# A change to a kernel

A Trainium2 kernel in raw Bass. Each change is traced through the code before it is run; then its result is given, and at the end why.

## The inputs

From the reference program:

~~~python
kernel_name = 'mk_xattn_ffn_d1_seqx_r8_f7d8eb'
~~~

The reference program's inputs, by name, type and shape:

~~~text
x: float32 [32, 56, 128]
ctx_1024: float32 [32, 1500, 128]
mask_BxSxS2_bf1: bool [32, 56, 1500]
L0_xattn_Wk: float32 [128, 128]
L0_xattn_bk: float32 [128]
L0_xattn_Wq: float32 [128, 128]
L0_xattn_bq: float32 [128]
L0_xattn_Wv: float32 [128, 128]
L0_xattn_bv: float32 [128]
L0_xattn_Wo: float32 [128, 128]
L0_xattn_bo: float32 [128]
L0_ffn_gate_w: float32 [128, 8]
L0_ffn_gate_b: float32 [8]
L0_ffn_w1: float32 [8, 128, 512]
L0_ffn_b1: float32 [8, 512]
L0_ffn_w2: float32 [8, 512, 128]
L0_ffn_b2: float32 [8, 128]
~~~

## The kernel

This version passes the check below. Parts that the changes do not touch are left out, as marked.

~~~python
from contextlib import ExitStack
import numpy as np
import concourse.bass as bass
from concourse import mybir
B, S, S2, D = 32, 56, 1500, 128
H, HD = 16, 8
E, FF, TOP_K = 8, 512, 2
CAP = int(1.25 * B * S / E)
SLOT_TILES, SLOT_TILE = 3, 96
SLOTS = SLOT_TILE * SLOT_TILES
PAD = 64
PAIRS = B // 2
GP = 2
GROUPS = PAIRS // GP
GT = GP * 2 * PAD
UNITS = 2 * PAIRS
KEYS = S + 1
HP = H // 2
HALF = H // 2
VW = 2 * (HD + 1)
# ... lines 21 to 25 left out
FAR = 8192.0
GONE = -1.0e30
CHUNKS = [(n, 4) for n in range(0, PAIRS, 4)]
KQ = 4
# ... lines 30 to 35 stand in the diff
    for g in range(FIRST, LAST):
        for kind, t in (("norm", g + 2), ("y", g - 1), ("moe", g - 2), ("qk", g + 2), ("v", g + 1)):
            if 0 <= t < GROUPS:
# ... lines 39 to 48 left out
def wait(eng, sem, value):
    if value <= 0:
        return
# ... lines 52 to 58 stand in the diff
    with ExitStack() as stack:
        def sb(name, shape, dt=f32):
            return stack.enter_context(nc.sbuf_tensor(name, shape, dt))
        def sem(name):
            return stack.enter_context(nc.semaphore(name))
        def dram(name, shape, dt=f32):
            return nc.dram_tensor(name, shape, dt, kind="Internal").ap()
        slots_d = dram("slots_d", (E * SLOTS, REC))
# ... lines 67 to 94 stand in the diff
        x2 = sb("x2", [128, PAIRS, D])
        ctxT = sb("ctxT", [128, B, 2, PAD])
        m8 = sb("m8", [128, PAIRS, S], u8)
        mc = sb("mc", [128, PAIRS, S], bf16)
        some = sb("some", [128, PAIRS], bf16)
        bias = sb("bias", [128, PAIRS, PAD], bf16)
        rows_kept = sb("rows_kept", [1, 1])
        all_gone = sb("all_gone", [1, 1], i32)
        key_sum = sb("key_sum", [128, D])
# ... lines 104 to 111 stand in the diff
        keys = sb("keys", [128, GT])
        head_keys = [sb(f"head_keys{i}", [128, HALF, GT]) for i in range(2)]
        vals = [sb(f"vals{i}", [128, 2 * GP, HP, VW]) for i in range(2)]
        row_max = sb("row_max", [128, GP, H])
        probs = [sb(f"probs{p}", [128, H, PAD]) for p in range(GP)]
# ... lines 117 to 119 left out
        yT = sb("yT", [128, GT])
        stat2, mv2 = sb("stat2", [128, GP, 6]), sb("mv2", [128, GP, 2])
        ve2, rs2, nb2 = (sb(n, [128, GP]) for n in ("ve2", "rs2", "nb2"))
# ... lines 123 to 127 left out
        onehot = sb("onehot", [128, TOP_K, GP, E])
        shares = sb("shares", [128, TOP_K, GP, E])
        taken = sb("taken", [128, GP, E], bf16)
        earlier = sb("earlier", [128, E], bf16)
        over = sb("over", [128, GP, E])
# ... lines 133 to 146 left out
        bank = [stack.enter_context(nc.psum_tensor(f"bank{i}", [128, 512], f32)) for i in range(8)]
        score_b, probT_b, ring_b = bank[0:2], bank[2:4], bank[5:7]
        av_p = bank[4][:, 0:HP * VW]
        post_p = bank[7][:, 0:GT]
# ... lines 151 to 173 stand in the diff
            sem(n) for n in ("x2_d", "stat2_d", "mv2_d", "ve2_d", "rs2_d", "nb2_d", "xn2_d"))
        top_d, route, gap_d, ratio_d, taken_d, earlier_d, place, slot_d, rec_d, token_d = (
            sem(n) for n in ("top_d", "route", "gap_d", "ratio_d", "taken_d", "earlier_d", "place", "slot_d", "rec_d",
                             "token_d"))
        disp_out = [sem(f"disp_out{i}") for i in range(RECS)]
        w1_in, w2_in = sem("w1_in"), sem("w2_in")
# ... lines 180 to 191 left out
        def ring(kind, t):
            return ring_b[RING[kind, t] % 2]
        def filled(kind, t):
            return RING[kind, t] + 1
        def posted(kind, t):
# ... lines 197 to 206 stand in the diff
            for k in range(TOP_K):
                sp.dma_start(choice_v[:, k], chosen[:, 0]).then_inc(choices_cleared, 16)
            sp.dma_start(b1_s[:], b1).then_inc(wb_in, 16)
            sp.dma_start(b2_s[:], b2.partition_broadcast(128).rearrange("p (e d) -> p e d", e=E)).then_inc(wb_in, 16)
            sp.dma_start(w1_s[:], w1v).then_inc(w1_in, 16)
            sp.dma_start(w2_s[:], w2v).then_inc(w2_in, 16)
# ... lines 213 to 228 left out
            sp.wait_ge(slots_cleared, 16)
        @block.gpsimd
        def _(pool):
            gp = nc.gpsimd
            gp.memset(ident[:], 0.0).then_inc(const_step, 1)
            gp.memset(minus_half[:], -0.5).then_inc(const_step, 1)
# ... lines 235 to 258 stand in the diff
                with pool.If(flag > 0):
                    gp.memset(key_sum[:], 0.0).then_inc(slow_step, 1)
                    quarters = ctx.rearrange("b (w c k) d -> (b w) c k d", w=KQ, k=KCH)
                    with pool.Fori(0, N_KCH) as c:
                        pool.wait_ge(slow_step, c * KCH + 1)
                        pool.dma_start(keys_c[:], quarters[:, c]).then_inc(slow_dma, 16)
                        pool.wait_ge(slow_dma, c * 16 + 16)
                        hold(pool, passed["pool"])
                        with pool.Fori(0, KCH) as k:
                            pool.wait_ge(slow_step, c * KCH + k + 1)
                            gp.tensor_tensor(key_sum[:], key_sum[:], keys_c[:, k, :], add).then_inc(slow_step, 1)
                    pool.wait_ge(slow_step, N_KCH * KCH + 1)
                    pool.dma_start(sums_d, key_sum[:]).then_inc(slow_dma, 16)
                    pool.wait_ge(slow_dma, 16 * N_KCH + 16)
                    pool.dma_start(quarter[:], sums_d.rearrange("(b w) d -> b w d", w=KQ)).then_inc(slow_dma, 16)
                    pool.wait_ge(slow_dma, 16 * N_KCH + 32)
                    for w in range(KQ):
                        gp.tensor_tensor(mean[:], mean[:], quarter[:, w, :], add).then_inc(slow_step, 1)
                        pool.wait_ge(slow_step, N_KCH * KCH + 2 + w)
                    gp.tensor_scalar(mean[:], mean[:], 1.0 / S2, None, mult).then_inc(slow_step, 1)
# ... lines 279 to 290 stand in the diff
                    pool.wait_ge(xn2_d, GP * (t + 1))
                    pool.wait_ge(rec_d, 2 * (t + 1))
# ... lines 293 to 297 left out
                for k in range(TOP_K):
                    gp.indirect_dma_start(
                        out=slots_d, out_offset=bass.IndirectOffsetOnAxis(ap=slot_i[t % 2][:, k, p:p + 1], axis=0),
# ... lines 301 to 306 stand in the diff
                    gp.tensor_copy(rec[t % RECS][:, :, TOKEN], token[:, GP * t:GP * (t + 1)]).then_inc(token_d, 1)
# ... lines 308 to 314 stand in the diff
                    scatter(g - 3, 1)
                    if g - 3 < GROUPS - 1:
                        pool.wait_ge(post_d, posted("rank", g - 3))
# ... lines 318 to 333 stand in the diff
                    gp.memset(zeros[:, :, TOKEN], FAR).then_inc(empties_done, 1)
            def send(e, i):
                if e == 0:
                    pool.wait_ge(choices_cleared, 16 * TOP_K)
# ... lines 338 to 345 left out
                send(e, e % 2)
        @block.scalar
# ... lines 348 to 365 stand in the diff
            def empty_qk(t):
                if t == 0:
                    act.wait_ge(bqs_done, 1)
                    act.wait_ge(keys_clear, 1)
                act.wait_ge(ring_d, filled("qk", t))
                wait(act, score_d, 4 * (t - 1))
                sc.activation(queries[t % 2][:], ring("qk", t)[:, 0:GT], ACT.Identity, bias=bqs[:], scale=SCALE)
# ... lines 373 to 379 stand in the diff
                act.wait_ge(ring_d, filled("v", t))
                wait(act, av_d, GP * (t - 1))
                for j in range(2):
                    half = slice(PAD * j, PAD * (j + 1))
                    last = sc.activation(vals[t % 2][half, :, :, (HD + 1) * j:(HD + 1) * j + HD],
                                         ring("v", t)[half, :].rearrange("k (b h two d) -> k b h two d", b=2 * GP,
                                                                         two=2, d=HD)[:, :, :, j, :], ACT.Copy)
                last.then_inc(ring_ev, 1)
# ... lines 388 to 396 stand in the diff
                sc.activation(xn2T[:], ring("moe", t)[:, 0:GT], ACT.Copy).then_inc(ring_ev, 1)
            def exponential(u):
# ... lines 399 to 401 left out
                heads = probs[u // 2 % GP][:, HALF * (u % 2):HALF * (u % 2 + 1), 0:KEYS]
# ... lines 403 to 412 left out
            def records(t):
                act.wait_ge(nb2_d, t + 1)
                wait(act, disp_out[t % RECS], 16 * TOP_K * GP * (t // RECS))
                for p in range(GP):
                    sc.activation(rec[t % RECS][:, p, 0:D], x2[:, GP * t + p, :], ACT.Identity, bias=nb2[:, p:p + 1],
                                  scale=rs2[:, p:p + 1]).then_inc(xn2_d, 1)
            normalise(0)
            for g in range(FIRST, LAST):
                attn = 0 <= g < GROUPS
                if attn:
                    evacuate(4 * g)
# ... lines 424 to 431 stand in the diff
                    empty_y(g - 1)
                exponential(4 * g + 2)
                if 0 <= g - 3 < GROUPS:
# ... lines 435 to 438 left out
                    evacuate(4 * g + 2)
                exponential(4 * g + 3)
# ... lines 441 to 447 stand in the diff
                    exponential(0)
                if 0 <= g + 1 < GROUPS:
# ... lines 450 to 455 stand in the diff
            def expert(e, i):
                act.wait_ge(xgT_d, e + 1)
                sc.activation(xgT[i][:], bank[4 + i][:, 0:SLOTS], ACT.Copy).then_inc(xgT_ev, 1)
# ... lines 459 to 462 left out
            for e in range(E):
                expert(e, e % 2)
# ... lines 465 to 536 stand in the diff
                p, i = u // 2 % GP, u % 2
                heads = score_b[i][:].rearrange("q (h k) -> q h k", k=PAD)[:, :, 0:KEYS]
                rows = row_max[:, p, HALF * i:HALF * (i + 1)]
                dve.wait_ge(score_d, u + 1)
                ve.reduce_max(rows, heads, X).then_inc(max_d, 1)
                wait(dve, probT_d, u - 3)
# ... lines 543 to 545 left out
            def divide(n):
# ... lines 547 to 552 left out
                ve.tensor_tensor(y[:, p, :].rearrange("q (h d) -> q h d", d=HD), heads[:, :, 0:HD],
                                 rden[:, p, :].unsqueeze(2).broadcast_to([128, H, HD]), mult).then_inc(y_d, 1)
            def residual(t):
                if t == 0:
                    dve.wait_ge(xbo_d, 1)
                dve.wait_ge(post_d, posted("wo", t))
                tiles = x2[:, GP * t:GP * (t + 1), :].rearrange("q p d -> q (p d)")
# ... lines 560 to 566 stand in the diff
                wait(dve, xn2_d, GP * t)
                ve.scalar_tensor_tensor(nb2[:], mv2[:, :, 0], -1.0, rs2[:], mult, mult).then_inc(nb2_d, 1)
            def per_tile(ap):
                return ap.unsqueeze(2).broadcast_to([128, GP, E])
            def choose(t):
                dve.wait_ge(post_d, posted("gate", t))
                hold(dve, passed["dve"])
                for p in range(GP):
                    ve.max(top[:, p, :], gate_p[:, E * p:E * (p + 1)]).then_inc(top_d, 1)
                dve.wait_ge(top_d, GP * (t + 1))
                hold(dve, passed["dve"])
                for p in range(GP):
                    last = ve.max_index(top_i[:, p, :], top[:, p, :], gate_p[:, E * p:E * (p + 1)])
                last.then_inc(post_read, 1)
# ... lines 581 to 587 stand in the diff
                ve.tensor_tensor(rec[t % RECS][:, :, LOWER], top_i[:, :, 0], top_i[:, :, 1], ALU.min).then_inc(rec_d, 1)
                dve.wait_ge(route, 4 * t + 1)
                wait(dve, earlier_d, GP * t + 1)
                ve.tensor_tensor(taken[:], onehot[:, 0], onehot[:, 1], add).then_inc(taken_d, 1)
            def weigh(t):
# ... lines 593 to 602 left out
                ve.tensor_tensor(rec[t % RECS][:, :, WEIGHT:WEIGHT + E], shares[:, 0], shares[:, 1], add)\
                    .then_inc(rec_d, 1)
# ... lines 605 to 611 stand in the diff
                dve.wait_ge(post_read, posted("rank", t))
                ve.tensor_tensor(slot_k[:], onehot[:], slot_e[:].unsqueeze(1).broadcast_to([128, TOP_K, GP, E]), mult)\
                    .then_inc(place, 1)
                dve.wait_ge(place, 3 * t + 3)
                if t >= 2:
                    dve.wait_ge(disp_out[(t - 2) % RECS], 16 * TOP_K * GP * ((t - 2) // RECS + 1))
                with nc.allow_low_precision(reason="slots are whole numbers, summed in float32"):
                    ve.reduce_sum(slot_i[t % 2][:], slot_k[:], X).then_inc(slot_d, 1)
            for g in range(FIRST, LAST):
# ... lines 621 to 624 left out
                if 0 <= g - 1 < GROUPS:
                    divide(GP * (g - 1) + 1)
# ... lines 627 to 645 stand in the diff
                for f in (1, 3):
                    dve.wait_ge(up_d, FC * e + f + 1)
                    ve.tensor_scalar(hid[i][:, f, :], bank[f][:, 0:SLOTS], b1_s[:, e, f:f + 1], 0.0, add, ALU.max)\
                        .then_inc(hid_v, 1)
                dve.wait_ge(xg_in[e], 16)
                wait(dve, comb_out[i], 16 * SLOT_TILES * (e // 2))
# ... lines 652 to 671 left out
            for c, (n, size) in enumerate(CHUNKS):
                dve.wait_ge(upper_in[c], 16)
                dve.wait_ge(lower_add, c + 1)
                tiles = x2[:, n:n + size, :]
                ve.tensor_tensor(tiles, tiles, chosen[:, 1, n:n + size, :], add).then_inc(out_d, 1)
        @block.tensor
        def _(pe):
            mm, tr = nc.tensor.matmul, nc.tensor.transpose
            def take_ring(kind, t):
                wait(pe, ring_ev, RING[kind, t] - 1)
            def take_post(kind, t):
                wait(pe, post_read, POST[kind, t])
            def transposes(to, tiles):
# ... lines 685 to 709 stand in the diff
                    last = mm(ring("v", t)[:, D * b:D * (b + 1)],
                              ctxT[:, 2 * GP * t + b].rearrange("c j k -> c (j k)"),
                              wvo_s[:, 0:D], start=True, stop=True)
                last.then_inc(ring_d, 1)
            def scores(u):
                if not 0 <= u < UNITS:
                    return
                n, i, t = u // 2, u % 2, u // 4
# ... lines 718 to 728 stand in the diff
                    first = 128 * (n % GP) + PAD * j
                    last = mm(heads[PAD * j:PAD * (j + 1)], queries[t % 2][lanes, first:first + PAD],
                              head_keys[t % 2][lanes, :, first:first + KEYS], start=False, stop=True,
                              skip_group_check=True)
                last.then_inc(score_d, 1)
# ... lines 734 to 765 left out
            def output(t):
                pe.wait_ge(ring_ev, filled("y", t))
                take_post("wo", t)
                for p in range(GP):
                    last = mm(post_p[:, 128 * p:128 * (p + 1)], yT[:, 128 * p:128 * (p + 1)], wvo_s[:, D:2 * D],
                              start=True, stop=True)
                last.then_inc(post_d, 1)
# ... lines 773 to 799 stand in the diff
                if 0 <= g - 1 < GROUPS:
# ... lines 801 to 817 left out
                if attn:
# ... lines 819 to 834 stand in the diff
                if 0 <= g - 2 < GROUPS:
# ... lines 836 to 838 left out
            def transpose_slots(e, i):
                pe.wait_ge(xg_in[e], 16)
                wait(pe, xgT_ev, e - 1)
                for t in range(SLOT_TILES):
                    last = tr(bank[4 + i][:, SLOT_TILE * t:SLOT_TILE * (t + 1)], xg[:, e, t, 0:D],
                              ident[0:SLOT_TILE, 0:SLOT_TILE])
                last.then_inc(xgT_d, 1)
            def expert(e, i):
# ... lines 847 to 858 left out
                wait(pe, obias_d, e - 1)
                for f in range(FC):
                    pe.wait_ge(hid_v if f % 2 else hid_a, 2 * e + 1 + f // 2)
                    for t in range(SLOT_TILES):
                        last = mm(bank[6 + i][0:SLOT_TILE, D * t:D * (t + 1)],
# ... lines 864 to 869 stand in the diff
def kernel(x, ctx_1024, mask_BxSxS2_bf1, L0_xattn_Wk, L0_xattn_bk, L0_xattn_Wq, L0_xattn_bq, L0_xattn_Wv,
           L0_xattn_bv, L0_xattn_Wo, L0_xattn_bo, L0_ffn_gate_w, L0_ffn_gate_b, L0_ffn_w1, L0_ffn_b1,
# ... lines 872 to 874 left out
    def by_pair(a):
        a = np.asarray(a)
        padded = np.zeros((B, PAD, a.shape[2]), a.dtype)
        padded[:, 0:S] = a
        return padded.reshape(PAIRS, 2, PAD, a.shape[2]).transpose(1, 2, 0, 3).reshape(2 * PAD, PAIRS, a.shape[2])
# ... lines 880 to 894 stand in the diff
    }
# ... lines 896 to 905 left out
~~~

## The check

Each version is built for the chip and then run in the instruction-level simulator with its race detector on. The run must end, and the outputs must be finite and agree with the reference within bounds. A version can fail by a data race, a semaphore race, a deadlock, NaN or inf, wrong values, a read of memory that it has not written, or a refusal by the build. The simulator fills memory that was never written with NaN and refuses most reads of bytes that still belong to an earlier tile.

## Change 1, to the kernel above

~~~diff
--- before.py
+++ after.py
@@ -30,6 +30,14 @@
 KCH = 25
 N_KCH = S2 // KQ // KCH
 FIRST, LAST = -2, GROUPS + 4
+WARM_START, WARM_KEYS, WARM_SLOTS = 12, 6, 30
+CB_BEFORE, CB_VALID, CB_CAUSAL, CB_BASE, CB_ONE = 128, 256, 384, 384 + S, 384 + S + GP * E
+CB = CB_ONE + 128
+CF_LAST, CF_EXPERT, CF_TOKEN = HALF, HALF + E, HALF + 2 * E
+CF = CF_TOKEN + PAIRS
+WQK = 2 * D + 3
+WVO_GATE, WVO_GB, WVO_BO = 2 * D, 2 * D + E, 2 * D + E + GP * E
+WVO = WVO_BO + D
 SCALE = float(1.0 / np.sqrt(np.float32(HD)))
 def ring_order():
     uses = []
@@ -52,7 +60,7 @@
     eng.wait_ge(sem, value)
 def hold(eng, passed):
     eng.sem_inc(passed, 1)
-def build(nc, x, ctx_t, ctx, mask, wqk, bqk, wvo, bvg, bo, gb, w1, b1, w2, b2, out):
+def build(nc, x, ctx_t, ctx, mask, wqk, wvo, consts_b, consts_f, w1, b1, w2, b2, out):
     f32, bf16, i32, u8 = mybir.dt.float32, mybir.dt.bfloat16, mybir.dt.int32, mybir.dt.uint8
     ALU, ACT, X = mybir.AluOpType, mybir.ActivationFunctionType, mybir.AxisListType.X
     add, sub, mult = ALU.add, ALU.subtract, ALU.mult
@@ -67,28 +75,19 @@
         choice_d = dram("choice_d", (N_DST, D))
         sums_d = dram("sums_d", (KQ * B, D))
         ident = sb("ident", [128, 128])
-        ident_b = sb("ident_b", [128, 128], bf16)
-        causal = sb("causal", [128, S], bf16)
-        before = sb("before", [128, 128], bf16)
-        valid = sb("valid", [128, 128], bf16)
-        one_row, one_row_b = sb("one_row", [1, 128]), sb("one_row_b", [1, 128], bf16)
-        base_row = sb("base_row", [1, GP, E], bf16)
-        head_of = sb("head_of", [128, HALF])
-        slot_base_i = sb("slot_base_i", [128, E], i32)
-        last_slot = sb("last_slot", [128, E])
-        expert_i = sb("expert_i", [128, E], i32)
-        expert_no = sb("expert_no", [128, E])
-        token_i = sb("token_i", [128, PAIRS], i32)
-        token = sb("token", [128, PAIRS])
-        row_ok, row_far = sb("row_ok", [128, 1]), sb("row_far", [128, 1])
-        minus_half = sb("minus_half", [128, PAIRS])
-        wqk_s = sb("wqk_s", [128, 2, D])
-        bqk_s = sb("bqk_s", [128, 2])
+        warm = sb("warm", [128, 512], bf16)
+        cb = sb("cb", [128, CB], bf16)
+        cf = sb("cf", [128, CF])
+        ident_b, before, valid = cb[:, 0:128], cb[:, CB_BEFORE:CB_BEFORE + 128], cb[:, CB_VALID:CB_VALID + 128]
+        causal, base_row, one_row_b = cb[:, CB_CAUSAL:CB_CAUSAL + S], cb[0:1, CB_BASE:CB_BASE + GP * E], cb[0:1, CB_ONE:CB]
+        head_of, last_slot = cf[:, 0:HALF], cf[:, CF_LAST:CF_LAST + E]
+        expert_no, token = cf[:, CF_EXPERT:CF_EXPERT + E], cf[:, CF_TOKEN:CF]
+        minus_half = sb("minus_half", [128, GP])
+        one_row = sb("one_row", [1, 128])
+        wqk_s = sb("wqk_s", [128, WQK])
         bqs = sb("bqs", [128, 1])
-        wvo_s = sb("wvo_s", [128, 2 * D + E])
-        bv_s = sb("bv_s", [128, 1])
-        bo_s = sb("bo_s", [128, D])
-        gb_s = sb("gb_s", [1, GP * E])
+        wvo_s = sb("wvo_s", [128, WVO])
+        bo_s = wvo_s[:, WVO_BO:WVO]
         b1_s = sb("b1_s", [128, E, FC])
         b2_s = sb("b2_s", [128, E, D])
         xs = sb("xs", [128, PAIRS, D])
@@ -104,8 +103,8 @@
         keys_c = sb("keys_c", [128, KCH, D])
         quarter = sb("quarter", [B, KQ, D])
         mean = sb("mean", [B, D])
-        stat1, mv1 = sb("stat1", [128, PAIRS, 6]), sb("mv1", [128, PAIRS, 2])
-        ve1, rs1, nb1 = (sb(n, [128, PAIRS]) for n in ("ve1", "rs1", "nb1"))
+        stat1, mv1 = sb("stat1", [128, GP, 6]), sb("mv1", [128, GP, 2])
+        ve1, rs1, nb1 = (sb(n, [128, GP]) for n in ("ve1", "rs1", "nb1"))
         xn = sb("xn", [128, GP, D])
         xnT = sb("xnT", [128, GT])
         queries = [sb(f"queries{i}", [128, GT]) for i in range(2)]
@@ -151,23 +150,23 @@
         gate_p = bank[7][:, GT:GT + GP * E]
         rank_p = bank[7][:, GT + GP * E:GT + 2 * GP * E]
         early_p = bank[4]
-        x0_in, x_in, wqk_in, ctx0_in, ctx_in, mask_in, bo_in, wvo_in, wb_in = (
-            sem(n) for n in ("x0_in", "x_in", "wqk_in", "ctx0_in", "ctx_in", "mask_in", "bo_in", "wvo_in", "wb_in"))
+        x_in = [sem(f"x_in{i}") for i in range(3)]
+        wqk_in, ctx0_in, ctx_in, mask_in, wvo_in, wb_in, consts_in = (
+            sem(n) for n in ("wqk_in", "ctx0_in", "ctx_in", "mask_in", "wvo_in", "wb_in", "consts_in"))
         mean_done, meanT_d, meanT_ev, slow_dma, slow_step = (
             sem(n) for n in ("mean_done", "meanT_d", "meanT_ev", "slow_dma", "slow_step"))
         slots_cleared, choices_cleared, zeros_done, empties_done = (
             sem(n) for n in ("slots_cleared", "choices_cleared", "zeros_done", "empties_done"))
         passed = {n: sem(f"passed_{n}") for n in ("dve", "pool")}
-        const_step, const_done, bias_step, bias_done, probs_clear, vals_clear, early_clear = (
-            sem(n) for n in ("const_step", "const_done", "bias_step", "bias_done", "probs_clear", "vals_clear",
-                             "early_clear"))
-        ident_done, vconst, heads_done, keys_clear = (
-            sem(n) for n in ("ident_done", "vconst", "heads_done", "keys_clear"))
+        const_step, warm_done, one_done, bias_step, bias_done, bias_late, probs_clear, vals_clear = (
+            sem(n) for n in ("const_step", "warm_done", "one_done", "bias_step", "bias_done", "bias_late", "probs_clear",
+                             "vals_clear"))
+        ident_done, keys_clear = sem("ident_done"), sem("keys_clear")
         kept_done, flag_step, flag_done, bqs_done = (sem(n) for n in ("kept_done", "flag_step", "flag_done", "bqs_done"))
         stat1_d, mv1_d, ve1_d, rs1_d, nb1_d, xn_d, xbo_d = (
             sem(n) for n in ("stat1_d", "mv1_d", "ve1_d", "rs1_d", "nb1_d", "xn_d", "xbo_d"))
         ring_d, ring_ev, post_d, post_read = (sem(n) for n in ("ring_d", "ring_ev", "post_d", "post_read"))
-        head_keys_d = sem("head_keys_d")
+        head_keys_d, first_keys_d = sem("head_keys_d"), sem("first_keys_d")
         score_d, max_d, sub_d, exp_d = (sem(n) for n in ("score_d", "max_d", "sub_d", "exp_d"))
         probT_d, probT_ev, av_d, rden_d, y_d = (sem(n) for n in ("probT_d", "probT_ev", "av_d", "rden_d", "y_d"))
         x2_d, stat2_d, mv2_d, ve2_d, rs2_d, nb2_d, xn2_d = (
@@ -197,10 +196,10 @@
             return POST[kind, t] + 1
         @block.sync
         def _(sp):
-            sp.dma_start(xs[:, 0:GP, :], x[:, 0:GP, :]).then_inc(x0_in, 16)
+            sp.dma_start(xs[:, 0:GP, :], x[:, 0:GP, :]).then_inc(x_in[0], 16)
             sp.dma_start(ctxT[:, 0:2 * GP], ctx_t[:, 0:2 * GP]).then_inc(ctx0_in, 16)
-            sp.dma_start(m8[:], mask).then_inc(mask_in, 16)
-            sp.dma_start(xs[:, GP:, :], x[:, GP:, :]).then_inc(x_in, 16)
+            sp.dma_start(xs[:, GP:2 * GP, :], x[:, GP:2 * GP, :]).then_inc(x_in[1], 16)
+            sp.dma_start(xs[:, 2 * GP:, :], x[:, 2 * GP:, :]).then_inc(x_in[2], 16)
             sp.dma_start(ctxT[:, 2 * GP:], ctx_t[:, 2 * GP:]).then_inc(ctx_in, 16)
             sp.wait_ge(empties_done, 2)
             sp.dma_start(slots_d.rearrange("(p a) r -> p a r", p=128), zeros[:]).then_inc(slots_cleared, 16)
@@ -235,24 +234,15 @@
             pool.wait_ge(const_step, 2)
             gp.affine_select(out=ident[:], in_=ident[:], compare_op=ALU.not_equal, fill=1.0, base=0,
                              pattern=[[-1, 128]], channel_multiplier=1).then_inc(ident_done, 1)
-            gp.memset(causal[:], 1.0).then_inc(const_step, 1)
-            pool.wait_ge(const_step, 3)
-            for j in range(2):
-                gp.affine_select(out=causal[PAD * j:PAD * (j + 1)], in_=causal[PAD * j:PAD * (j + 1)],
-                                 compare_op=ALU.is_ge, fill=0.0, base=0, pattern=[[-1, S]],
-                                 channel_multiplier=1).then_inc(const_step, 1)
-                pool.wait_ge(const_step, 4 + j)
-            pool.wait_ge(ve1_d, 1)
-            gp.tensor_tensor(rs1[:, 0:GP], ve1[:, 0:GP], minus_half[:, 0:GP], ALU.pow).then_inc(rs1_d, 1)
-            gp.memset(before[:], 1.0).then_inc(const_step, 1)
-            pool.wait_ge(const_step, 6)
-            gp.affine_select(out=before[:], in_=before[:], compare_op=ALU.is_ge, fill=0.0, base=-1,
-                             pattern=[[1, 128]], channel_multiplier=-1).then_inc(const_step, 1)
-            gp.iota(slot_base_i[:], [[SLOTS, E]], base=0, channel_multiplier=0).then_inc(const_step, 1)
-            gp.iota(expert_i[:], [[1, E]], base=0, channel_multiplier=0).then_inc(const_step, 1)
-            gp.iota(token_i[:], [[1, PAIRS]], base=0, channel_multiplier=PAIRS).then_inc(const_step, 1)
             gp.memset(mean[:], 0.0).then_inc(const_step, 1)
             gp.memset(earlier[:], 0.0).then_inc(earlier_d, 1)
+            gp.memset(vals[0][:], 0.0).then_inc(vals_clear, 1)
+            def power1(t):
+                pool.wait_ge(ve1_d, t + 1)
+                wait(pool, xn_d, GP * t)
+                gp.tensor_tensor(rs1[:], ve1[:], minus_half[:], ALU.pow).then_inc(rs1_d, 1)
+            power1(0)
+            gp.memset(vals[1][:], 0.0).then_inc(vals_clear, 1)
             def means():
                 pool.wait_ge(flag_done, 1)
                 flag = pool.value_load(all_gone[0:1, 0:1], min_val=0, max_val=1)
@@ -279,12 +269,14 @@
                     pool.wait_ge(slow_step, N_KCH * KCH + 2 + KQ)
                 pool.sem_inc(mean_done, 1)
             def mask_keys(t):
-                if t == 0:
-                    pool.wait_ge(heads_done, 1)
                 pool.wait_ge(ring_ev, filled("qk", t))
                 wait(pool, score_d, 4 * (t - 1))
-                gp.tensor_tensor(head_keys[t % 2][:], keys[:].unsqueeze(1).broadcast_to([128, HALF, GT]),
-                                 head_of[:].unsqueeze(2).broadcast_to([128, HALF, GT]), mult)\
+                if t == 0:
+                    pool.wait_ge(consts_in, 32)
+                cols = slice(128 if t == 0 else 0, GT)
+                size = cols.stop - cols.start
+                gp.tensor_tensor(head_keys[t % 2][:, :, cols], keys[:, cols].unsqueeze(1).broadcast_to([128, HALF, size]),
+                                 head_of.unsqueeze(2).broadcast_to([128, HALF, size]), mult)\
                     .then_inc(head_keys_d, 1)
             def scatter(t, p):
                 if p == 0:
@@ -301,6 +293,10 @@
                         in_=rec[t % RECS][:, p, :], in_offset=None, bounds_check=E * SLOTS - 1,
                         oob_is_err=False).then_inc(disp_out[t % RECS], 16)
             for g in range(FIRST, LAST):
+                if g == -2:
+                    means()
+                if 0 <= g + 3 < GROUPS:
+                    power1(g + 3)
                 if 0 <= g - 3 < GROUPS:
                     t = g - 3
                     wait(pool, disp_out[t % RECS], 16 * TOP_K * GP * (t // RECS))
@@ -308,7 +304,7 @@
                     scatter(t, 0)
                 if 0 <= g - 1 < GROUPS:
                     pool.wait_ge(ve2_d, g)
-                    gp.tensor_tensor(rs2[:], ve2[:], minus_half[:, 0:GP], ALU.pow).then_inc(rs2_d, 1)
+                    gp.tensor_tensor(rs2[:], ve2[:], minus_half[:], ALU.pow).then_inc(rs2_d, 1)
                 if 0 <= g + 2 < GROUPS:
                     mask_keys(g + 2)
                 if 0 <= g - 3 < GROUPS:
@@ -318,16 +314,13 @@
                         for p in range(GP):
                             pool.wait_ge(earlier_d, GP * (g - 3) + p + 1)
                             gp.tensor_tensor(earlier[:], earlier[:], taken[:, p, :], add).then_inc(earlier_d, 1)
-                if g == -2:
-                    pool.wait_ge(ve1_d, 2)
-                    gp.tensor_tensor(rs1[:, GP:], ve1[:, GP:], minus_half[:, GP:], ALU.pow).then_inc(rs1_d, 1)
-                    means()
                 if g == -1:
-                    pool.wait_ge(x_in, 16)
-                    pool.wait_ge(x0_in, 16)
-                    pool.wait_ge(bo_in, 16)
-                    gp.tensor_tensor(x2[:], xs[:], bo_s[:].unsqueeze(1).broadcast_to([128, PAIRS, D]), add)\
+                    for i in range(3):
+                        pool.wait_ge(x_in[i], 16)
+                    pool.wait_ge(wvo_in, 16)
+                    gp.tensor_tensor(x2[:], xs[:], bo_s.unsqueeze(1).broadcast_to([128, PAIRS, D]), add)\
                         .then_inc(xbo_d, 1)
+                if g == 0:
                     gp.memset(chosen[:, 0], 0.0).then_inc(empties_done, 1)
                     gp.memset(zeros[:], 0.0).then_inc(zeros_done, 1)
                     pool.wait_ge(zeros_done, 1)
@@ -348,18 +341,16 @@
         def _(act):
             sc = nc.scalar
             act.dma_start(wqk_s[:], wqk).then_inc(wqk_in, 16)
-            act.dma_start(bqk_s[:], bqk).then_inc(wqk_in, 16)
+            act.dma_start(m8[:], mask).then_inc(mask_in, 16)
+            act.dma_start(cb[:], consts_b).then_inc(consts_in, 16)
+            act.dma_start(cf[:], consts_f).then_inc(consts_in, 16)
             act.dma_start(wvo_s[:], wvo).then_inc(wvo_in, 16)
-            act.dma_start(bv_s[:], bvg).then_inc(wvo_in, 16)
-            act.dma_start(gb_s[:], gb).then_inc(wvo_in, 16)
-            act.dma_start(bo_s[:], bo).then_inc(bo_in, 16)
             def normalise(t):
-                act.wait_ge(nb1_d, 1 if t == 0 else 2)
+                act.wait_ge(nb1_d, t + 1)
                 wait(act, ring_d, filled("norm", t - 1) if t else 0)
                 for p in range(GP):
-                    n = GP * t + p
-                    sc.activation(xn[:, p, :], xs[:, n, :], ACT.Identity, bias=nb1[:, n:n + 1],
-                                  scale=rs1[:, n:n + 1]).then_inc(xn_d, 1)
+                    sc.activation(xn[:, p, :], xs[:, GP * t + p, :], ACT.Identity, bias=nb1[:, p:p + 1],
+                                  scale=rs1[:, p:p + 1]).then_inc(xn_d, 1)
             def empty_norm(t):
                 act.wait_ge(ring_d, filled("norm", t))
                 sc.activation(xnT[:], ring("norm", t)[:, 0:GT], ACT.Copy).then_inc(ring_ev, 1)
@@ -373,7 +364,7 @@
                 wait(act, head_keys_d, t)
                 sc.activation(keys[:].rearrange("p (b k) -> p b k", k=PAD)[:, :, 0:S],
                               ring("qk", t)[:, GT:GT + 2 * GP * S].rearrange("p (b k) -> p b k", k=S), ACT.Identity,
-                              bias=bqk_s[:, 1:2]).then_inc(ring_ev, 1)
+                              bias=wqk_s[:, 2 * D + 1:2 * D + 2]).then_inc(ring_ev, 1)
             def empty_v(t):
                 if t == 0:
                     act.wait_ge(vals_clear, 3)
@@ -388,9 +379,8 @@
             def empty_y(t):
                 act.wait_ge(ring_d, filled("y", t))
                 wait(act, post_d, posted("wo", t - 1) if t else 0)
-                if t == 0:
-                    act.wait_ge(wvo_in, 48)
-                sc.activation(yT[:], ring("y", t)[:, 0:GT], ACT.Identity, bias=bv_s[:]).then_inc(ring_ev, 1)
+                sc.activation(yT[:], ring("y", t)[:, 0:GT], ACT.Identity, bias=wqk_s[:, 2 * D + 2:2 * D + 3])\
+                    .then_inc(ring_ev, 1)
             def empty_moe(t):
                 act.wait_ge(ring_d, filled("moe", t))
                 wait(act, post_d, posted("gate", t - 1) if t else 0)
@@ -424,8 +414,6 @@
                     exponential(4 * g + 1)
                 if 0 <= g + 2 < GROUPS:
                     empty_norm(g + 2)
-                if 0 <= g < GROUPS - 3 or g == -1:
-                    normalise(g + 3)
                 if attn:
                     evacuate(4 * g + 1)
                 if 0 <= g - 1 < GROUPS:
@@ -441,7 +429,8 @@
                 if 0 <= g + 2 < GROUPS:
                     empty_qk(g + 2)
                 if g == FIRST:
-                    normalise(1)
+                    act.wait_ge(bias_step, 1)
+                    sc.activation(bias[:, GP:, 0:S], mc[:, GP:, :], ACT.Copy, bias=GONE, scale=-GONE).then_inc(bias_late, 1)
                 if attn:
                     evacuate(4 * g + 3)
                 if g == -1:
@@ -450,6 +439,8 @@
                     empty_v(g + 1)
                 if g >= 0:
                     exponential(4 * g + 4)
+                if 0 <= g + 3 < GROUPS:
+                    normalise(g + 3)
                 if 0 <= g - 1 < GROUPS:
                     records(g - 1)
             act.wait_ge(wb_in, 32)
@@ -465,72 +456,60 @@
         @block.vector
         def _(dve):
             ve = nc.vector
-            def stats(first, n, tiles, stat, mv, stat_d, mv_d, done):
-                for p in range(n):
+            def stats(first, tiles, stat, mv, stat_d, mv_d, done):
+                for p in range(GP):
                     ve.bn_stats(stat[:, p, :], tiles[:, first + p, :]).then_inc(stat_d, 1)
-                dve.wait_ge(stat_d, done + n)
+                dve.wait_ge(stat_d, done + GP)
                 hold(dve, passed["dve"])
-                for p in range(n):
+                for p in range(GP):
                     ve.bn_aggr(mv[:, p, :], stat[:, p, :]).then_inc(mv_d, 1)
-                dve.wait_ge(mv_d, done + n)
-            ve.memset(vals[0][:], 0.0).then_inc(vals_clear, 1)
-            ve.memset(one_row[:], 1.0).then_inc(vconst, 1)
-            ve.memset(one_row_b[:], 1.0).then_inc(vconst, 1)
+                dve.wait_ge(mv_d, done + GP)
+            def statistics1(t):
+                if t < 3:
+                    dve.wait_ge(x_in[t], 16)
+                hold(dve, passed["dve"])
+                stats(GP * t, xs, stat1, mv1, stat1_d, mv1_d, GP * t)
+                wait(dve, rs1_d, t)
+                ve.tensor_scalar(ve1[:], mv1[:, :, 1], 1e-5, None, add).then_inc(ve1_d, 1)
+            def shift1(t):
+                dve.wait_ge(rs1_d, t + 1)
+                wait(dve, xn_d, GP * t)
+                ve.scalar_tensor_tensor(nb1[:], mv1[:, :, 0], -1.0, rs1[:], mult, mult).then_inc(nb1_d, 1)
+            ve.memset(warm[:], 1.0).then_inc(warm_done, 1)
             ve.memset(keys[:], 0.0).then_inc(keys_clear, 1)
-            dve.wait_ge(x0_in, 16)
-            hold(dve, passed["dve"])
-            stats(0, GP, xs, stat1, mv1, stat1_d, mv1_d, 0)
-            ve.tensor_scalar(ve1[:, 0:GP], mv1[:, 0:GP, 1], 1e-5, None, add).then_inc(ve1_d, 1)
-            dve.wait_ge(ident_done, 1)
-            ve.tensor_copy(ident_b[:], ident[:]).then_inc(vconst, 1)
-            ve.reduce_sum(head_of[:], ident[:].rearrange("p (a h d) -> p h a d", a=2, d=HD),
-                          mybir.AxisListType.XY).then_inc(heads_done, 1)
-            dve.wait_ge(wqk_in, 32)
-            ve.tensor_scalar(bqs[:], bqk_s[:, 0:1], SCALE, None, mult).then_inc(bqs_done, 1)
-            dve.wait_ge(rs1_d, 1)
-            ve.scalar_tensor_tensor(nb1[:, 0:GP], mv1[:, 0:GP, 0], -1.0, rs1[:, 0:GP], mult, mult).then_inc(nb1_d, 1)
-            ve.reduce_sum(row_ok[:], ident[:].rearrange("p (j q) -> p j q", j=2)[:, :, 0:S], mybir.AxisListType.XY)\
-                .then_inc(vconst, 1)
-            ve.memset(valid[:], 1.0).then_inc(vconst, 1)
             for p in range(GP):
-                ve.memset(probs[p][:], 0.0).then_inc(probs_clear, 1)
-            ve.memset(vals[1][:], 0.0).then_inc(vals_clear, 1)
+                ve.memset(probs[p][:, :, KEYS:PAD], 0.0).then_inc(probs_clear, 1)
+            ve.memset(one_row[:], 1.0).then_inc(one_done, 1)
+            statistics1(0)
+            dve.wait_ge(wqk_in, 16)
+            ve.tensor_scalar(bqs[:], wqk_s[:, 2 * D:2 * D + 1], SCALE, None, mult).then_inc(bqs_done, 1)
+            shift1(0)
+            dve.wait_ge(mask_in, 16)
+            dve.wait_ge(consts_in, 32)
+            ve.tensor_tensor(mc[:], m8[:], causal.unsqueeze(1).broadcast_to([128, PAIRS, S]), mult).then_inc(bias_step, 1)
+            dve.wait_ge(bias_step, 1)
+            ve.reduce_max(some[:], mc[:], X).then_inc(bias_step, 1)
+            ve.tensor_scalar(bias[:, 0:GP, 0:S], mc[:, 0:GP, :], -1.0, -GONE, add, mult)
+            dve.wait_ge(bias_step, 2)
+            ve.tensor_scalar(bias[:, :, S], some[:], GONE, None, mult).then_inc(bias_done, 1)
+            dve.wait_ge(kept_done, 1)
+            ve.reduce_sum(rows_kept[:], early_p[0:1, 0:PAIRS], X).then_inc(flag_step, 1)
+            dve.wait_ge(flag_step, 1)
+            ve.tensor_scalar(all_gone[:], rows_kept[:], B * S - 0.5, None, ALU.is_lt).then_inc(flag_done, 1)
+            statistics1(1)
             dve.wait_ge(vals_clear, 2)
             for i in range(2):
                 ve.memset(vals[i][0:PAD, :, :, HD], 1.0)
                 last = ve.memset(vals[i][PAD:128, :, :, VW - 1], 1.0)
             last.then_inc(vals_clear, 1)
-            dve.wait_ge(mask_in, 16)
-            dve.wait_ge(const_step, 5)
-            ve.tensor_tensor(mc[:], m8[:], causal[:].unsqueeze(1).broadcast_to([128, PAIRS, S]), mult)\
-                .then_inc(bias_step, 1)
-            ve.memset(bias[:], GONE).then_inc(bias_step, 1)
-            dve.wait_ge(bias_step, 2)
-            ve.reduce_max(some[:], mc[:], X).then_inc(bias_step, 1)
-            dve.wait_ge(bias_step, 3)
-            ve.tensor_scalar(bias[:, :, 0:S], mc[:], -1.0, -GONE, add, mult)
-            ve.tensor_scalar(bias[:, :, S], some[:], GONE, None, mult).then_inc(bias_done, 1)
-            dve.wait_ge(vconst, 5)
-            dve.wait_ge(const_step, 11)
-            ve.tensor_scalar(before[:], before[:], row_ok[:], None, mult).then_inc(vconst, 1)
-            ve.tensor_scalar(valid[:], valid[:], row_ok[:], None, mult).then_inc(vconst, 1)
-            ve.tensor_scalar(row_far[:], row_ok[:], FAR, -FAR, mult, add).then_inc(vconst, 1)
-            ve.tensor_copy(expert_no[:], expert_i[:]).then_inc(vconst, 1)
-            ve.tensor_copy(token[:], token_i[:]).then_inc(vconst, 1)
-            ve.tensor_scalar(last_slot[:], slot_base_i[:], CAP - 0.5, None, add).then_inc(vconst, 1)
-            ve.tensor_copy(base_row[:], slot_base_i[0:1].unsqueeze(1).broadcast_to([1, GP, E])).then_inc(vconst, 1)
-            dve.wait_ge(vconst, 12)
-            ve.tensor_scalar(last_slot[:], last_slot[:], row_ok[:], row_far[:], mult, add).then_inc(const_done, 1)
-            dve.wait_ge(kept_done, 1)
-            ve.reduce_sum(rows_kept[:], early_p[0:1, 0:PAIRS], X).then_inc(flag_step, 1)
-            dve.wait_ge(flag_step, 1)
-            ve.tensor_scalar(all_gone[:], rows_kept[:], B * S - 0.5, None, ALU.is_lt).then_inc(flag_done, 1)
-            dve.wait_ge(x_in, 16)
-            hold(dve, passed["dve"])
-            stats(GP, PAIRS - GP, xs, stat1[:, GP:], mv1[:, GP:], stat1_d, mv1_d, GP)
-            ve.tensor_scalar(ve1[:, GP:], mv1[:, GP:, 1], 1e-5, None, add).then_inc(ve1_d, 1)
-            dve.wait_ge(rs1_d, 2)
-            ve.scalar_tensor_tensor(nb1[:, GP:], mv1[:, GP:, 0], -1.0, rs1[:, GP:], mult, mult).then_inc(nb1_d, 1)
+            shift1(1)
+            dve.wait_ge(ring_ev, filled("qk", 0))
+            ve.tensor_tensor(head_keys[0][:, :, 0:128], keys[:, 0:128].unsqueeze(1).broadcast_to([128, HALF, 128]),
+                             head_of.unsqueeze(2).broadcast_to([128, HALF, 128]), mult).then_inc(first_keys_d, 1)
+            dve.wait_ge(meanT_d, 1)
+            dve.wait_ge(ctx0_in, 16)
+            dve.wait_ge(ctx_in, 16)
+            ve.tensor_copy(ctxT[:, :, :, S], early_p[:, 0:B].unsqueeze(2).broadcast_to([128, B, 2])).then_inc(meanT_ev, 1)
             def softmax(u):
                 if not 0 <= u < UNITS:
                     return
@@ -560,7 +539,7 @@
                 ve.tensor_tensor(tiles, tiles, post_p, add).then_inc(post_read, 1)
                 dve.wait_ge(post_read, posted("wo", t))
                 hold(dve, passed["dve"])
-                stats(GP * t, GP, x2, stat2, mv2, stat2_d, mv2_d, GP * t)
+                stats(GP * t, x2, stat2, mv2, stat2_d, mv2_d, GP * t)
                 ve.tensor_scalar(ve2[:], mv2[:, :, 1], 1e-5, None, add).then_inc(ve2_d, 1)
             def shift(t):
                 dve.wait_ge(rs2_d, t + 1)
@@ -581,7 +560,7 @@
                 wait(dve, ratio_d, t)
                 ve.tensor_tensor(gap[:], top[:, :, 1], top[:, :, 0], sub).then_inc(gap_d, 1)
                 dve.wait_ge(post_read, posted("gate", t))
-                ve.tensor_tensor(onehot[:], expert_no[:].unsqueeze(1).unsqueeze(1).broadcast_to([128, TOP_K, GP, E]),
+                ve.tensor_tensor(onehot[:], expert_no.unsqueeze(1).unsqueeze(1).broadcast_to([128, TOP_K, GP, E]),
                                  top_i[:, :, 0:TOP_K].rearrange("q p k -> q k p").unsqueeze(3)
                                  .broadcast_to([128, TOP_K, GP, E]), ALU.is_equal).then_inc(route, 1)
                 wait(dve, disp_out[t % RECS], 16 * TOP_K * GP * (t // RECS))
@@ -605,7 +584,7 @@
             def slots(t):
                 dve.wait_ge(post_d, posted("rank", t))
                 rank = rank_p.rearrange("q (p e) -> q p e", e=E)
-                ve.tensor_tensor(over[:], rank, last_slot[:].unsqueeze(1).broadcast_to([128, GP, E]), ALU.is_gt)\
+                ve.tensor_tensor(over[:], rank, last_slot.unsqueeze(1).broadcast_to([128, GP, E]), ALU.is_gt)\
                     .then_inc(place, 1)
                 dve.wait_ge(place, 3 * t + 2)
                 ve.scalar_tensor_tensor(slot_e[:], over[:], FAR, rank, mult, add).then_inc(post_read, 1)
@@ -627,19 +606,18 @@
                 softmax(4 * g + 2)
                 if post:
                     weigh(g - 3)
+                if 0 <= g + 3 < GROUPS and g > -2:
+                    statistics1(g + 3)
                 softmax(4 * g + 3)
                 if post:
                     slots(g - 3)
+                if 0 <= g + 3 < GROUPS and g > -2:
+                    shift1(g + 3)
                 if 0 <= g < GROUPS:
                     divide(GP * g)
                 if 0 <= g - 1 < GROUPS:
                     residual(g - 1)
                 softmax(4 * g + 4)
-                if g == -1:
-                    dve.wait_ge(meanT_d, 1)
-                    dve.wait_ge(ctx0_in, 16)
-                    dve.wait_ge(ctx_in, 16)
-                    ve.tensor_copy(ctxT[:, :, :, S], early_p[:, 0:B].unsqueeze(2).broadcast_to([128, B, 2])).then_inc(meanT_ev, 1)
                 if 0 <= g - 1 < GROUPS:
                     shift(g - 1)
             def expert(e, i):
@@ -685,25 +663,28 @@
                 for p in range(GP):
                     last = tr(to[:, 128 * p:128 * (p + 1)], tiles[:, p, 0:D], ident[:])
                 return last
+            def keep_warm(n):
+                for _ in range(n):
+                    mm(bank[0][:], warm[:, 0:128], warm[:], start=True, stop=True)
             def norm(t):
                 pe.wait_ge(xn_d, GP * (t + 1))
                 take_ring("norm", t)
                 transposes(ring("norm", t), xn).then_inc(ring_d, 1)
             def project(t):
                 if t == 0:
-                    pe.wait_ge(wqk_in, 32)
+                    pe.wait_ge(wqk_in, 16)
                     pe.wait_ge(ctx0_in, 16)
                 if t == 1:
                     pe.wait_ge(ctx_in, 16)
                 pe.wait_ge(ring_ev, filled("norm", t))
                 take_ring("qk", t)
                 to = ring("qk", t)
-                mm(to[:, 0:GT], wqk_s[:, 0, :], xnT[:], start=True, stop=True)
-                mm(to[:, GT:GT + 2 * GP * S], wqk_s[:, 1, :], ctxT[:, 2 * GP * t:2 * GP * (t + 1), 0, 0:S],
+                mm(to[:, 0:GT], wqk_s[:, 0:D], xnT[:], start=True, stop=True)
+                mm(to[:, GT:GT + 2 * GP * S], wqk_s[:, D:2 * D], ctxT[:, 2 * GP * t:2 * GP * (t + 1), 0, 0:S],
                    start=True, stop=True).then_inc(ring_d, 1)
             def values(t):
                 if t == 0:
-                    pe.wait_ge(wvo_in, 48)
+                    pe.wait_ge(wvo_in, 16)
                     pe.wait_ge(meanT_ev, 1)
                 take_ring("v", t)
                 for b in range(2 * GP):
@@ -718,11 +699,17 @@
                 wait(pe, sub_d, u - 1)
                 if u == 0:
                     pe.wait_ge(bias_done, 1)
-                if u % 4 == 0:
+                    pe.wait_ge(ring_ev, filled("qk", 0))
+                    pe.wait_ge(first_keys_d, 1)
+                if u == 2:
+                    pe.wait_ge(head_keys_d, 1)
+                if u == 4:
+                    pe.wait_ge(bias_late, 1)
+                if u % 4 == 0 and u:
                     pe.wait_ge(ring_ev, filled("qk", t))
                     pe.wait_ge(head_keys_d, t + 1)
                 heads = score_b[i][:].rearrange("q (h k) -> q h k", k=PAD)[:, :, 0:KEYS]
-                mm(heads, ident_b[:], bias[:, n, 0:KEYS].unsqueeze(1).broadcast_to([128, HALF, KEYS]),
+                mm(heads, ident_b, bias[:, n, 0:KEYS].unsqueeze(1).broadcast_to([128, HALF, KEYS]),
                    start=True, stop=False, skip_group_check=True)
                 lanes = slice(HALF * HD * i, HALF * HD * (i + 1))
                 for j in range(2):
@@ -773,27 +760,36 @@
             def gate(t):
                 pe.wait_ge(ring_ev, filled("moe", t))
                 take_post("gate", t)
-                mm(gate_p, one_row[:], gb_s[:], start=True, stop=False, skip_group_check=True)
+                mm(gate_p, one_row[:], wvo_s[0:1, WVO_GB:WVO_GB + GP * E], start=True, stop=False, skip_group_check=True)
                 for p in range(GP):
                     last = mm(gate_p[:, E * p:E * (p + 1)], xn2T[:, 128 * p:128 * (p + 1)],
-                              wvo_s[:, 2 * D:2 * D + E], start=False, stop=True, skip_group_check=True)
+                              wvo_s[:, WVO_GATE:WVO_GATE + E], start=False, stop=True, skip_group_check=True)
                 last.then_inc(post_d, 1)
             def ranks(t):
-                if t == 0:
-                    pe.wait_ge(const_done, 1)
                 pe.wait_ge(taken_d, t + 1)
                 pe.wait_ge(earlier_d, GP * t + 1)
                 take_post("rank", t)
-                mm(rank_p, before[:], taken[:].rearrange("q p e -> q (p e)"), start=True, stop=False,
+                mm(rank_p, before, taken[:].rearrange("q p e -> q (p e)"), start=True, stop=False,
                    skip_group_check=True)
-                mm(rank_p, one_row_b[:], base_row[:].rearrange("o p e -> o (p e)"), start=False, stop=False,
+                mm(rank_p, one_row_b, base_row, start=False, stop=False,
                    skip_group_check=True)
-                mm(rank_p[:, E:2 * E], valid[:], taken[:, 0, :], start=False, stop=False, skip_group_check=True)
-                mm(rank_p, valid[:], earlier[:].unsqueeze(1).broadcast_to([128, GP, E]), start=False, stop=True,
+                mm(rank_p[:, E:2 * E], valid, taken[:, 0, :], start=False, stop=False, skip_group_check=True)
+                mm(rank_p, valid, earlier[:].unsqueeze(1).broadcast_to([128, GP, E]), start=False, stop=True,
                    skip_group_check=True).then_inc(post_d, 1)
+            pe.wait_ge(warm_done, 1)
+            keep_warm(WARM_START)
             pe.wait_ge(ident_done, 1)
             for g in range(FIRST, LAST):
                 attn = 0 <= g < GROUPS
+                if g == -1:
+                    pe.wait_ge(bias_step, 2)
+                    mm(early_p[0:1, 0:PAIRS], valid[:, 0:1], some[:], start=True, stop=True).then_inc(kept_done, 1)
+                    pe.wait_ge(flag_step, 1)
+                    pe.wait_ge(mean_done, 1)
+                    tr(early_p[:, 0:B], mean[:], ident[0:B, 0:B]).then_inc(meanT_d, 1)
+                    keep_warm(WARM_KEYS)
+                    scores(0)
+                    scores(1)
                 if attn:
                     transpose_probs(4 * g)
                 scores(4 * g + 2) if g >= 0 else None
@@ -819,16 +815,6 @@
                     mix(GP * g)
                 if 0 <= g + 2 < GROUPS:
                     project(g + 2)
-                if g == -2:
-                    pe.wait_ge(const_done, 1)
-                    pe.wait_ge(bias_step, 3)
-                    mm(early_p[0:1, 0:PAIRS], valid[:, 0:1], some[:], start=True, stop=True).then_inc(kept_done, 1)
-                if g == -1:
-                    scores(0)
-                    scores(1)
-                    pe.wait_ge(flag_step, 1)
-                    pe.wait_ge(mean_done, 1)
-                    tr(early_p[:, 0:B], mean[:], ident[0:B, 0:B]).then_inc(meanT_d, 1)
                 if attn:
                     transpose_probs(4 * g + 3)
                     scores(4 * g + 5)
@@ -864,6 +850,7 @@
                                   hid[i][:, f, SLOT_TILE * t:SLOT_TILE * (t + 1)], w2_s[:, e, f, :],
                                   start=(f == 0 and t == 0), stop=(f == FC - 1), skip_group_check=True)
                 last.then_inc(down_d, 1)
+            keep_warm(WARM_SLOTS)
             transpose_slots(0, 0)
             for e in range(E):
                 expert(e, e % 2)
@@ -880,15 +867,24 @@
     ctx_1024 = np.asarray(ctx_1024)
     ctx_t = np.zeros((D, B, 2, PAD), ctx_1024.dtype)
     ctx_t[:, :, :, 0:S] = ctx_1024[:, 0:S].transpose(2, 0, 1)[:, :, None]
+    wqk = np.concatenate([np.asarray(L0_xattn_Wq), np.asarray(L0_xattn_Wk), np.asarray(L0_xattn_bq)[:, None],
+                          np.asarray(L0_xattn_bk)[:, None], np.asarray(L0_xattn_bv)[:, None]], 1)
+    wvo = np.concatenate([np.asarray(L0_xattn_Wv), np.asarray(L0_xattn_Wo), np.asarray(L0_ffn_gate_w),
+                          np.broadcast_to(np.tile(np.asarray(L0_ffn_gate_b), GP), (128, GP * E)),
+                          np.broadcast_to(np.asarray(L0_xattn_bo), (128, D))], 1)
+    p, c = np.arange(128)[:, None], np.arange(128)[None, :]
+    row_ok = p % PAD < S
+    base = SLOTS * np.arange(E)[None, :]
+    consts_b = np.concatenate([p == c, (c > p) & row_ok, (c >= 0) & row_ok, np.arange(S)[None, :] <= p % PAD,
+                               np.broadcast_to(np.tile(base, GP), (128, GP * E)), np.ones((128, 128))], 1)\
+        .astype(mybir.dt.np(mybir.dt.bfloat16))
+    consts_f = np.concatenate([p % PAD // HD == np.arange(HALF)[None, :], np.where(row_ok, base + CAP - 0.5, -FAR),
+                               np.broadcast_to(np.arange(E)[None, :], (128, E)), p * PAIRS + np.arange(PAIRS)[None, :]], 1)\
+        .astype(np.float32)
     arrays = {
         "x": by_pair(x), "ctx_t": ctx_t, "ctx": ctx_1024,
         "mask": by_pair(np.asarray(mask_BxSxS2_bf1)[:, :, 0:S].view(np.uint8)),
-        "wqk": np.stack([np.asarray(L0_xattn_Wq), np.asarray(L0_xattn_Wk)], 1),
-        "bqk": np.stack([np.asarray(L0_xattn_bq), np.asarray(L0_xattn_bk)], 1),
-        "wvo": np.concatenate([np.asarray(L0_xattn_Wv), np.asarray(L0_xattn_Wo), np.asarray(L0_ffn_gate_w)], 1),
-        "bvg": np.asarray(L0_xattn_bv).reshape(D, 1),
-        "bo": np.broadcast_to(np.asarray(L0_xattn_bo), (128, D)),
-        "gb": np.tile(np.asarray(L0_ffn_gate_b), GP).reshape(1, GP * E),
+        "wqk": wqk, "wvo": wvo, "consts_b": consts_b, "consts_f": consts_f,
         "w1": np.asarray(L0_ffn_w1),
         "b1": np.asarray(L0_ffn_b1).reshape(E, FC, 128).transpose(2, 0, 1),
         "w2": np.asarray(L0_ffn_w2), "b2": np.asarray(L0_ffn_b2).reshape(E * D),
~~~

### Trace

1. Hunks in order.
- Constants: warm-up counts, column offsets of `cb`, `cf`, `wqk_s`, `wvo_s`.
- `build` takes `consts_b`, `consts_f`. The on-chip mask, identity and index tiles become views of `cb` (bf16) and `cf` (f32). The biases move into `wqk_s` and `wvo_s`.
- `stat1, mv1, ve1, rs1, nb1` shrink from PAIRS to GP columns, reused for each group.
- Semaphores: `x_in[0..2]`, `consts_in`, `warm_done`, `one_done`, `bias_late`, `first_keys_d`.
- SP and ACT DMAs are rearranged.
- Pool: `power1(t)`, memsets of `vals`, a split `mask_keys(0)`, `means` moved to the top of g=-2, clears moved to g=0.
- ACT: `normalise(g + 3)` at the end of each trip, and the late bias.
- DVE: `statistics1`/`shift1` per group, the first keys, the mean copy before the loop.
- PE: `keep_warm` into bank 0, and `kept_done`, the mean transpose and scores 0 and 1 at the head of g=-1.
- Host arrays.

2. Do the packed columns match? `cb`: 128+128+128+56+16+128 = 584; `CB_ONE` = 384+56+16 = 456 and `CB` = 584. `cf`: 8+8+8+16 = 40 = `CF`. `wqk`: 128+128+3 = 259. `wvo`: 256+8+16+128 = 408, with gate at 256, its bias at 264 and bo at 280. All agree.

3. Same values? Old `before` kept c-p-1 >= 0, times `row_ok`; new is `(c > p) & row_ok`. Old `row_ok` summed identity columns 0:56 of each 64, so p%64 < 56. Old `head_of` is p//8 mod 8; new `p % PAD // HD` is the same. `last_slot` is base+CAP-0.5, or -8192 on padding rows, as before. Base 288*e is at most 2016 = 63*32, exact in bf16.

4. Are constants loaded before use? Both DMAs increment `consts_in`, and the waits are for the full 32 on DVE and on Pool in `mask_keys(0)`. PE reads `valid` after `bias_step` 2, which DVE raises after its `consts_in` wait. `ident_b` in `scores(0)` follows `bias_done`. Three removed waits were on `const_done`; its data now arrive by this route. `bo_s` is read by Pool after `wvo_in` 16, `bv` by ACT after `bqs_done`, which follows `wqk_in` 16. `one_done` has no waiter, but `one_row` is written on DVE ahead of the work that leads to `gate(0)`.

5. Reused statistics. t=0: `ve1_d`=1, Pool writes `rs1`, `nb1_d`=1, `xn_d` reaches 2. t=1: DVE overwrites `ve1` after `wait(dve, rs1_d, 1)`; Pool overwrites `rs1` after `xn_d` 2. ACT's normalisation waited for `nb1_d`, so DVE's read of `rs1` is covered too. `nb1` is overwritten after `xn_d` 2. `mv1` is read by DVE in `shift1(t-1)` and rewritten by `bn_aggr` in `statistics1(t)`, after the wait for `stat1_d`, whose `bn_stats` increments come after that read on DVE and cover it. Input: t=0,1,2 wait for their own part, and `x_in[2]` covers the rest.

6. Does start-up deadlock? PE at g=-2 runs norm(0) and project(0), needing `normalise(0)` and `empty_norm(0)`. At g=-1 it waits for `bias_step` 2, free of PE, then raises `kept_done`; DVE raises `flag_step` and `flag_done`; Pool's `means` ends with `mean_done`; PE transposes the mean. Pool then does `power1(1)`: `ve1_d` 2 comes from `statistics1(1)`, straight after the flag. DVE's `shift1(1)` gets `rs1_d` 2, then `first_keys_d`, then the mean copy. PE `scores(0)` needs `first_keys_d`, which waits for nothing later on PE. ACT's bias copy needs only `bias_step` 1. No cycle.

7. Later trips: DVE `shift1(g + 3)` waits for Pool `power1(g + 3)` at the top of trip g, which waits for `normalise(g + 2)`, the end of ACT's trip g-1. Before that ACT does `exponential(4g)`, fed by DVE's `softmax(4g)` at the end of its trip g-1. For g=0, `exponential(0)` is fed by `softmax(0)` at g=-1, after `shift1(2)`, which needs `xn_d` 4 from `normalise(1)` at ACT's g=-2. Pool's `rs2` wait, for the later `residual(g-1)`, stands after `power1`. The last is g=4, t=7. The chain advances.

8. `mean`: its memset raises `const_step` to 3, which nobody waits for, and `sem_inc(mean_done)` does not itself show engine completion. Could PE read stale bytes? `power1(0)` follows the memset on Pool; the Trainium skill says a Pool instruction completes when all eight cores are done, and each core takes its shares in turn. DVE waits for `rs1_d` 1 in `shift1(0)` before `flag_step`, and PE waits for `flag_step` 1. The memset is ordered.

9. `keys` has a new reader: DVE reads columns 0:128 for `head_keys[0]`, while `empty_qk(1)` waits only for Pool through `head_keys_d` 1. Can ACT overwrite first? `empty_qk(1)` waits for `filled("qk", 1)`; PE's project(1) comes after `scores(0)`, which waits for `first_keys_d`. That closes it. Pool writes columns 128:256, disjoint; units 2 and 3 wait for `head_keys_d` 1. `mask_keys(2)` rewrites the buffer after `score_d` 4.

10. Bias: DVE writes pairs 0 and 1, columns 0:56, plus column 56 for all pairs; ACT writes pairs 2 to 15, columns 0:56. PE reads 0:57 only, so dropping the memset is harmless. Units 0 to 3 use pairs 0 and 1; u=4 waits for `bias_late`. ACT's scale and bias are immediates, which ACTIVATE accepts: 1e30*mc-1e30 gives 0 or -1e30. `probs` columns 57:64 are cleared and 0:57 written by the exponentials.

11. Bank 0 warm-ups: 512 f32 columns fill one bank from initialised bf16 `warm`. The first two bursts precede every score. The last follows the attention transposes, whose probabilities come after DVE's reading of unit 30. Bank 4 is rewritten by the mean transpose after `flag_step`, and values(0) waits for `meanT_ev`.

12. `vals_clear` gets 2 from Pool, DVE waits for 2 and makes it 3, as `empty_v(0)` asks. The g=0 clears still give `empties_done` 2, and the first scatter comes at g=3. The waits inside the omitted scatter lines are not shown.

13. No printed line yields a fault. The riskiest access is DVE's early read of `keys`, closed by `pe.wait_ge(first_keys_d, 1)` ahead of project(1). The forecast is a pass, with remaining doubt in the omitted lines.

Verdict before the run: it passes the check (chance of passing: 80 in 100).

### Result

The version passed the check. It also gave the right result on a Trainium2 chip.

## Why change 1 passed

A near version failed with a data race:

~~~text
RaceCondition: Serialization hazard (Pool instruction with Q7 core 0 writing SBUF partitions 64-79 then Pool instruction with Q7 core 4 writing SBUF partitions 64-79): the earlier instruction is Pool instruction #17 and engine Pool is only synchronized with Pool instructions through #13 when the current instruction issues; two Q7 cores both reading, or both writing, the same 16 SBUF partitions at the same time can corrupt data and hang the Pool engine (seen on trn2 hardware). Make the Pool engine wait for the earlier instruction's completion before it issues the current one.
Earlier instruction:
[cut]
~~~

From that version to this one:

~~~diff
--- before.py
+++ after.py
@@ -244,8 +244,4 @@
             power1(0)
             gp.memset(vals[1][:], 0.0).then_inc(vals_clear, 1)
-            pool.wait_ge(vals_clear, 2)
-            for i in range(2):
-                gp.memset(vals[i][0:PAD, :, :, HD], 1.0).then_inc(vals_clear, 1)
-                gp.memset(vals[i][PAD:128, :, :, VW - 1], 1.0).then_inc(vals_clear, 1)
             def means():
                 pool.wait_ge(flag_done, 1)
@@ -372,5 +368,5 @@
             def empty_v(t):
                 if t == 0:
-                    act.wait_ge(vals_clear, 6)
+                    act.wait_ge(vals_clear, 3)
                 act.wait_ge(ring_d, filled("v", t))
                 wait(act, av_d, GP * (t - 1))
@@ -502,4 +498,9 @@
             ve.tensor_scalar(all_gone[:], rows_kept[:], B * S - 0.5, None, ALU.is_lt).then_inc(flag_done, 1)
             statistics1(1)
+            dve.wait_ge(vals_clear, 2)
+            for i in range(2):
+                ve.memset(vals[i][0:PAD, :, :, HD], 1.0)
+                last = ve.memset(vals[i][PAD:128, :, :, VW - 1], 1.0)
+            last.then_inc(vals_clear, 1)
             shift1(1)
             dve.wait_ge(ring_ev, filled("qk", 0))
~~~

The easiest place to break was the clearing of `vals`, which the change moves from DVE to Pool. The message supplies the rule: two Q7 cores must not write the same 16 SBUF partitions at the same time. Cores count from an operand's start partition, and the Trainium skill's GPSIMD page adds that consecutive Pool instructions are no barrier between cores.

In the near version Pool also ran `gp.memset(vals[i][PAD:128, :, :, VW - 1], 1.0)`. That operand starts at partition 64, so core 0 writes 64-79. A later full-height instruction starting at 0 has core 4 there. The later one is likely the `gp.tensor_tensor(rs1[:], ...)` of `power1(1)`; the cut message does not name it. Its waits, on `ve1_d` and `xn_d`, imply no completion of that memset, and only ACT waited for `vals_clear` 6.

This version keeps on Pool the whole-tile memsets, which start at partition 0 like the other printed Pool compute. `dve.wait_ge(vals_clear, 2)` orders them before the ones, now written by `ve.memset` on DVE, which has no Q7 cores. ACT accordingly waits for 3.

The kernel before the change did have Pool `affine_select` on `causal[PAD * j:PAD * (j + 1)]`; `pool.wait_ge(const_step, 4 + j)` protected it, and the change removes both.

The trace in hindsight. The forecast was right. Step 12 comes nearest: it counts `vals_clear` to 2 on Pool and 3 after DVE. But no step asks from which partition each Pool operand starts, the risk that the near version met; step 8 uses core-by-core order only for `mean`.

Step 4 is false in "Three removed waits were on `const_done`": the diff removes two, one in `ranks` and one at g == -2.

Step 11 leans on left-out lines of the exponentials and transposes, and step 6 on the left-out call of `norm`. The pass and the chip run leave no failure to assign to the omitted scatter waits of step 12.

To carry over. When memsets move onto Pool, take each operand's start partition, map its Q7 cores from there, and require a Pool wait on completion or an explicit Pool drain before another Pool instruction whose different core writes the same 16 partitions.
